# A change to a kernel

A Trainium2 kernel in Tile for eight cores. Each change is traced through the code before it is run; then its result is given, and at the end why.

## The inputs

From the reference program:

~~~python
kernel_name = 'mk_conv_attn_hybrid_d2_conv_nchw384_2a8d00'
~~~

The reference program's inputs, by name, type and shape, before any split over the cores:

~~~text
x: bfloat16 [8, 384, 32, 32]
L0_conv_qkv_w: bfloat16 [384, 1152]
L0_conv_qkv_b: bfloat16 [1152]
L0_conv_proj_w: bfloat16 [384, 384]
L0_conv_proj_b: bfloat16 [384]
L0_conv_mlp_w1: bfloat16 [2, 192]
L0_conv_mlp_b1: bfloat16 [192]
L0_conv_mlp_w2: bfloat16 [192, 8]
L0_conv_mlp_b2: bfloat16 [8]
L1_attn_qkv_w: bfloat16 [1152, 384]
L1_attn_proj_w: bfloat16 [384, 384]
L1_attn_proj_b: bfloat16 [384]
L1_ffn_W1: bfloat16 [1536, 384]
L1_ffn_b1: bfloat16 [1536]
L1_ffn_W2: bfloat16 [384, 1536]
L1_ffn_b2: bfloat16 [384]
~~~

## The kernel

This version passes the check below. Parts that the changes do not touch are left out, as marked.

~~~python
import math
from collections import deque
from contextlib import ExitStack
import numpy as np
import ml_dtypes
import concourse.bass as bass
import concourse.tile as tile
from concourse import mybir
from concourse.libnrt import PhysicalAddress
from concourse.replica_groups import get_dma_mask_from_physical, logical_to_physical_core_id
F32 = mybir.dt.float32
BF = mybir.dt.bfloat16
ALU = mybir.AluOpType
ACTF = mybir.ActivationFunctionType
AX = mybir.AxisListType
L = 128.0 - 1e-5
HOT = {(0, 1, 3), (1, 1, 2)}
BIG = 2.0**100
def input_shard_spec():
    return {"x": (("core_a", "core_b", "hbm"), None, None, None)}
def _consts():
    c = {}
    A = np.zeros((128, 3, 32), np.float32)
    AT = np.zeros((32, 3, 128), np.float32)
# ... lines 25 to 39 left out
    M = np.full((128, 2), BIG, np.float32)
# ... lines 41 to 49 left out
    for h in range(2):
        rows = slice(64 * h, 64 * h + 64)
        for t in range(4):
            i8[rows, t, 2 * t + h] = 1.0
# ... lines 54 to 57 left out
    g = np.zeros((2, 63, 64), np.float32)
    g[0] = np.arange(-31, 33)[None, :]
    g[1] = np.arange(-31, 32)[:, None]
    return c, b, g.reshape(2, 4032)
PE, ACT, DVE, POOL, SP = (
# ... lines 63 to 68 left out
OFF = dict(
    E=0, hid=32, xb=48, xg=54, xgr=150.25, grid=60, tabS=68, wqp=76.5, wq0=82.5, hold=32,
    w1n=132, wp1n=139, w1T=57.5, F1=48, F2=57, y1=66, t1b=66, tsq=72, xp=78,
    qT=90, kT=98, V0=106, O0=114, wp0n=122, OT0=126, t2=90, t2b=102, u=108, O1=114, tsq2=120,
    t1=132, V1=144, qk1=150.25, OT1=126, wp1T=162.25, AT=162.5, y2=132, res=144, rt2=150.25,
    GT1=0, f1n=6, f2n=15, GT2=24, ymx=26, ymn=27, gath=0,
)
def kernel(tc: tile.TileContext, ins: dict, outs: list) -> None:
    nc = tc.nc
    out = outs[0]
    V, S, P, T = nc.vector, nc.scalar, nc.gpsimd, nc.tensor
    es = ExitStack()
    AR = es.enter_context(tc.tile_pool(name="arena", bufs=1))
    K = es.enter_context(tc.tile_pool(name="keep", bufs=1))
    W = es.enter_context(tc.tile_pool(name="work", bufs=2))
    PT = es.enter_context(tc.tile_pool(name="pt", bufs=8))
    dram = es.enter_context(tc.tile_pool(name="dram", bufs=1, space=bass.MemoryType.DRAM))
    psS = es.enter_context(tc.tile_pool(name="psS", bufs=2, space=bass.MemoryType.PSUM))
    psA = es.enter_context(tc.tile_pool(name="psA", bufs=2, space=bass.MemoryType.PSUM))
    psM = es.enter_context(tc.tile_pool(name="psM", bufs=2, space=bass.MemoryType.PSUM))
    def big(nm, shape, dt):
        return AR.tile(shape, dt, name=nm, offset=int(OFF[nm] * 1024))
    def wf():
        return W.tile([128, 512], F32, name="wf", tag="wf", bufs=4)
    def wb():
        return W.tile([128, 512], BF, name="wb", tag="wb", bufs=8)
    def pm_():
        return psM.tile([128, 512], F32, name="pm")
    cf, cb, cg = _consts()
    def const(nm, arr, dt, eng):
        if dt == BF:
            arr = arr.astype(ml_dtypes.bfloat16)
        h = nc.inline_tensor(np.ascontiguousarray(arr))
        t = big(nm, list(arr.shape), dt) if nm in OFF else K.tile(list(arr.shape), dt, name="c_" + nm)
        eng.dma_start(out=t[:], in_=h[:, :])
        return t
    x = ins["x"].rearrange("o (t p) h w -> p (o t) (h w)", p=128)
    xb = big("xb", [128, 3, 1024], BF)
    for ct in range(3):
        nc.sync.dma_start(out=xb[:, ct, :], in_=x[:, ct, :])
    grid = const("grid", cg, BF, nc.scalar)
    w1m = K.tile([2, 192], BF, name="w1m")
    nc.scalar.dma_start(out=w1m[:], in_=ins["L0_conv_mlp_w1"][:, :])
    b1m = K.tile([128, 2], BF, name="b1m")
    b1v = ins["L0_conv_mlp_b1"].rearrange("(p o) -> p o", o=1)
    nc.scalar.dma_start(out=b1m[:, 0:1], in_=b1v[0:128, :])
    nc.scalar.dma_start(out=b1m[0:64, 1:2], in_=b1v[128:192, :])
    nc.scalar.dma_start(out=b1m[64:128, 1:2], in_=b1v[128:192, :])
    cA = const("A", cf["A"], F32, nc.scalar)
    cAT = const("AT", cf["AT"], F32, nc.scalar)
    wq0 = big("wq0", [128, 3, 1152], BF)
    for ct in range(3):
        nc.sync.dma_start(out=wq0[:, ct, :], in_=ins["L0_conv_qkv_w"].rearrange("(t p) o -> p t o", p=128)[:, ct, :])
    w2p = K.tile([128, 2, 32], BF, name="w2p")
    V.memset(w2p[:], 0.0)
    w2v = ins["L0_conv_mlp_w2"]
    nc.sync.dma_start(out=w2p[:, 0, 0:8], in_=w2v[0:128, :])
    nc.sync.dma_start(out=w2p[0:64, 1, 0:8], in_=w2v[128:192, :])
    nc.sync.dma_start(out=w2p[64:128, 1, 0:8], in_=w2v[128:192, :])
    b2m = K.tile([128, 1], BF, name="b2m")
    V.memset(b2m[:], 0.0)
    for g in range(4):
        nc.sync.dma_start(out=b2m[32 * g : 32 * g + 8, :], in_=ins["L0_conv_mlp_b2"].rearrange("(p o) -> p o", o=1))
    bq = K.tile([128, 8], BF, name="bq")
    V.memset(bq[:], 0.0)
    qkb = ins["L0_conv_qkv_b"]
    for h in range(2):
        nc.sync.dma_start(
            out=bq[64 * h : 64 * h + 48, :], in_=qkb[0:768].rearrange("(j h d) -> d h j", h=2, d=48)[:, h, :]
        )
    bv = K.tile([128, 3], BF, name="bv")
    nc.sync.dma_start(out=bv[:], in_=qkb[768:1152].rearrange("(t p) -> p t", p=128))
    cB = const("B", cb, BF, nc.sync)
    eye, cen = cB[:, 0:128], cB[:, 128:256]
    i8 = cB[:, 256:288].rearrange("p (t r) -> p t r", r=8)
    t8 = cB[:, 288:800].rearrange("p (t r) -> p t r", r=128)
    G1, G2 = cB[:, 800:860], cB[:, 860:875]
    wp0n = big("wp0n", [128, 3, 384], BF)
    nc.sync.dma_start(out=wp0n[:], in_=ins["L0_conv_proj_w"].rearrange("(t p) c -> p t c", p=128))
    bp0 = K.tile([128, 3], BF, name="bp0")
    nc.sync.dma_start(out=bp0[:], in_=ins["L0_conv_proj_b"].rearrange("(t p) -> p t", p=128))
    w1n = big("w1n", [128, 9, 384], BF)
    nc.sync.dma_start(out=w1n[:], in_=ins["L1_attn_qkv_w"].rearrange("(t p) c -> p t c", p=128))
    wp1n = big("wp1n", [128, 3, 384], BF)
    nc.sync.dma_start(out=wp1n[:], in_=ins["L1_attn_proj_w"].rearrange("(t p) c -> p t c", p=128))
    man = tc.manual_schedule(engines={PE, ACT, DVE, POOL})
    man.__enter__()
    st = K.tile([128, 3, 2, 6], F32, name="st")
    mv = K.tile([128, 3, 2], F32, name="mv")
    me = K.tile([128, 3, 2], F32, name="me")
    mhalf = K.tile([128, 4], F32, name="mhalf")
    P.memset(mhalf[:], -0.5)
    V1 = big("V1", [128, 8, 6, 65], BF)
    P.memset(V1[:, :, :, 64:65], 1.0)
    b1f = K.tile([128, 2], F32, name="b1f")
    P.tensor_copy(b1f[:], b1m[:])
    for ct in range(3):
        for hf in range(2):
            V.bn_stats(st[:, ct, hf, :], xb[:, ct, hf * 512 : hf * 512 + 512])
        V.bn_aggr(mv[:, ct, :], st[:, ct, :, :])
    V.tensor_copy(me[:, :, 0], mv[:, :, 0])
    V.tensor_tensor(me[:, :, 1], mv[:, :, 0], mv[:, :, 0], op=ALU.mult)
    V.tensor_tensor(me[:, :, 1], me[:, :, 1], mv[:, :, 1], op=ALU.add)
    hid = big("hid", [128, 6 * 1008], BF)
    def hidden(k):
        ps = psS.tile([128, 2, 512], F32, name="ps")
        for q in range(2):
            if k < 4:
                m0 = (2 * k + q) * 504
                T.matmul(ps[:, q, 0:504], w1m[:, 0:128], grid[:, m0 : m0 + 504], start=True, stop=True)
            else:
                for r in range(2):
                    m0 = r * 2016 + (2 * (k - 4) + q) * 504
                    T.matmul(
                        ps[64 * r : 64 * r + 64, q, 0:504], w1m[:, 128:192], grid[:, m0 : m0 + 504], start=True, stop=True
                    )
        S.activation(
            hid[:, k * 1008 : k * 1008 + 1008].rearrange("p (q n) -> p q n", q=2),
            ps[:, :, 0:504],
            ACTF.Gelu,
            bias=b1f[:, (0 if k < 4 else 1) : (1 if k < 4 else 2)],
            scale=1.0 / 31.0,
        )
    for k in range(3):
        hidden(k)
    pg = pm_()
    for ct in range(3):
        T.matmul(pg[0:32, 0:2], cA[:, ct * 32 : ct * 32 + 32], me[:, ct, :], start=ct == 0, stop=ct == 2)
    gs = K.tile([32, 2], F32, name="gs")
    gt = K.tile([32, 2], F32, name="gt")
    V.tensor_copy(gs[:], pg[0:32, 0:2])
    V.tensor_tensor(gt[:, 0:1], gs[:, 0:1], gs[:, 0:1], op=ALU.mult)
    V.tensor_tensor(gt[:, 0:1], gs[:, 1:2], gt[:, 0:1], op=ALU.subtract)
    V.tensor_scalar(gt[:, 0:1], gt[:, 0:1], 0.0, 1e-5, op0=ALU.max, op1=ALU.add)
    P.tensor_tensor(gt[:, 0:1], gt[:, 0:1], mhalf[0:32, 0:1], op=ALU.pow)
    V.scalar_tensor_tensor(gt[:, 1:2], gs[:, 0:1], -1.0, gt[:, 0:1], op0=ALU.mult, op1=ALU.mult)
    pg2 = pm_()
    for ct in range(3):
        T.matmul(pg2[:, 2 * ct : 2 * ct + 2], cAT[:, ct * 128 : ct * 128 + 128], gt[:], start=True, stop=True)
    sc = K.tile([128, 3, 2], F32, name="sc")
    V.tensor_copy(sc[:], pg2[:, 0:6].rearrange("p (t k) -> p t k", k=2))
    wqp = big("wqp", [128, 3, 8, 2, 64], BF)
    P.memset(wqp[:], 0.0)
    for ct in range(3):
        P.tensor_copy(wqp[:, ct, :, :, 0:48], wq0[:, ct, 0:768].rearrange("p (j h d) -> p j h d", h=2, d=48))
    bqf = K.tile([128, 8], F32, name="bqf")
    P.tensor_copy(bqf[:], bq[:])
    b2f = K.tile([128, 1], F32, name="b2f")
    P.tensor_copy(b2f[:], b2m[:])
    xg = big("xg", [128, 3, 1024], BF)
    xgr = big("xgr", [128, 3, 1024], BF)
    for ct in range(3):
        V.tensor_scalar(xg[:, ct, :], xb[:, ct, :], sc[:, ct, 0:1], sc[:, ct, 1:2], op0=ALU.mult, op1=ALU.add)
    for ct in range(3):
        V.tensor_scalar(
            xgr[:, ct, :].rearrange("p (y x) -> p y x", x=32),
            xb[:, ct, :].rearrange("p (y x) -> p y x", x=32)[:, :, ::-1],
            sc[:, ct, 0:1],
            sc[:, ct, 1:2],
            op0=ALU.mult,
            op1=ALU.add,
        )
    for k in range(3, 6):
        hidden(k)
    qT = big("qT", [128, 4, 1024], BF)
    kT = big("kT", [128, 4, 1024], BF)
    V0 = big("V0", [128, 8, 8, 49], BF)
    V.memset(V0[:, :, :, 48:49], 1.0)
    def l0_qk(j, hf, eng="v"):
        ps = pm_()
        for ct in range(3):
            T.matmul(
                ps[:],
                wqp[:, ct, j, :, :].rearrange("p h d -> p (h d)"),
                (xg if j < 4 else xgr)[:, ct, hf * 512 : hf * 512 + 512],
                start=ct == 0,
                stop=ct == 2,
            )
        if j < 4:
            dst = qT[:, j, :].rearrange("p (x y) -> p y x", y=32)[:, hf * 16 : hf * 16 + 16, :]
            V.tensor_scalar(dst, ps[:].rearrange("p (y x) -> p y x", x=32), bqf[:, j : j + 1], None, op0=ALU.add)
        else:
            V.tensor_scalar(kT[:, j - 4, hf * 512 : hf * 512 + 512], ps[:], bqf[:, j : j + 1], None, op0=ALU.add)
    def l0_v(kt):
        ps = pm_()
        for ct in range(3):
            T.matmul(
                ps[:, 0:384], xgr[:, ct, kt * 128 : kt * 128 + 128], wq0[:, ct, 768:1152], start=ct == 0, stop=ct == 2
            )
        V.tensor_copy(V0[:, kt, :, 0:48], ps[:, 0:384].rearrange("p (h d) -> p h d", d=48))
    l0_qk(0, 0)
    l0_qk(0, 1)
    l0_qk(4, 0)
    tabS = big("tabS", [128, 1008], BF)
    ps = psS.tile([128, 2, 512], F32, name="ps")
    for q in range(2):
        for g in range(4):
            m0 = (2 * g + q) * 504
            T.matmul(ps[32 * g : 32 * g + 32, q, 0:504], w2p[:, 0, :], hid[:, m0 : m0 + 504], start=True, stop=False)
        for g in range(4):
            r, c0 = g // 2, 4032 + ((2 * g + q) % 4) * 504
            rr = slice(64 * r, 64 * r + 64)
            T.matmul(ps[32 * g : 32 * g + 32, q, 0:504], w2p[rr, 1, :], hid[rr, c0 : c0 + 504], start=False, stop=True)
    S.preload_act_table_set("natural_log_exp_and_others")
    S.activation(tabS[:].rearrange("p (q n) -> p q n", q=2), ps[:, :, 0:504], ACTF.Exp, bias=b2f[:, 0:1])
    tab = dram.tile([8, 4032], BF, name="tab")
    for g in range(4):
        nc.sync.dma_start(out=tab[:, g * 1008 : g * 1008 + 1008], in_=tabS[32 * g : 32 * g + 8, :])
    E = big("E", [128, 8, 2048], BF)
    tap = tab[:]
    for h in range(8):
        for a in range(4):
            nc.sync.dma_start(
                out=E[32 * a : 32 * a + 32, h, 0:2044],
                in_=bass.AP(tap.tensor, tap.offset + h * 4032 + 3 - a, [[64, 32], [1, 2044]]),
            )
    E4 = E[:].rearrange("p h (x u) -> p h x u", u=64)
    cM = const("M", cf["M"], F32, nc.sync)
    vecs = K.tile([128, 24], BF, name="vecs")
    vecf = K.tile([128, 24], F32, name="vecf")
    nc.sync.dma_start(out=vecs[:, 0:3], in_=ins["L1_attn_proj_b"].rearrange("(t p) -> p t", p=128))
    nc.sync.dma_start(out=vecs[:, 3:15], in_=ins["L1_ffn_b1"].rearrange("(t p) -> p t", p=128))
    nc.sync.dma_start(out=vecs[:, 15:18], in_=ins["L1_ffn_b2"].rearrange("(t p) -> p t", p=128))
    bp1f, fb1f, fb2f = vecf[:, 0:3], vecf[:, 3:15], vecf[:, 15:18]
    ones = K.tile([128, 128], BF, name="ones")
    onesf = K.tile([1, 128], F32, name="onesf")
    eyef = K.tile([128, 128], F32, name="eyef")
    cb63 = K.tile([128, 1], F32, name="cb63")
    epst = K.tile([128, 1], F32, name="epst")
# ... lines 298 to 304 left out
    bp0f = K.tile([128, 3], F32, name="bp0f")
    def late_x():
        for ct in range(3):
            P.tensor_copy(
                xp[:, ct, :].rearrange("p (x y) -> p y x", y=32), xb[:, ct, :].rearrange("p (y x) -> p y x", x=32)
            )
        pb = pm_()
        for ct in range(3):
            for k in range(3):
                T.matmul(
                    pb[:, ct : ct + 1], wp0n[:, k, ct * 128 : ct * 128 + 128], bv[:, k : k + 1], start=k == 0, stop=k == 2
                )
        V.tensor_tensor(bp0f[:], pb[:, 0:3], bp0[:], op=ALU.add)
    w1T = big("w1T", [128, 3, 1152], BF)
    wp1T = big("wp1T", [128, 3, 384], BF)
    def l1_weights():
        rs = K.tile([128, 9], F32, name="w1rs")
        for j0 in range(0, 9, 3):
            def red(j0=j0):
                for j in range(j0, j0 + 3):
                    jk = wb()
                    S.activation(jk[:, 0:384], w1n[:, j, :], ACTF.Copy, scale=1.0 / 384, accum_out=rs[:, j : j + 1])
                for j in range(j0, j0 + 3):
                    P.tensor_scalar(w1n[:, j, :], w1n[:, j, :], rs[:, j : j + 1], 0.0, op0=ALU.subtract, op1=ALU.add)
            yield red
        for j0 in range(0, 9, 3):
            for ct in range(3):
                def tr(j0=j0, ct=ct):
                    ps = pm_()
                    for j in range(j0, j0 + 3):
                        T.matmul(
                            ps[:, (j - j0) * 128 : (j - j0) * 128 + 128],
                            w1n[:, j, ct * 128 : ct * 128 + 128],
                            cen if j < 6 else eye,
                            start=True,
                            stop=True,
                        )
                    V.tensor_copy(w1T[:, ct, j0 * 128 : j0 * 128 + 384], ps[:, 0:384])
                yield tr
        for ct in range(3):
            def trp(ct=ct):
                ps = pm_()
                for j in range(3):
                    T.matmul(
                        ps[:, j * 128 : j * 128 + 128], wp1n[:, j, ct * 128 : ct * 128 + 128], eye, start=True, stop=True
                    )
                V.tensor_copy(wp1T[:, ct, :], ps[:, 0:384])
# ... lines 352 to 361 left out
    class Block:
        def __init__(self, l, hf, p):
            self.l, self.hf, self.p = l, hf, p
            self.hs = slice(hf * 512, hf * 512 + 512)
            self.pt = {}
        def scores(self, kt, dst=None):
            k, q, o = (kT, qT, 0) if self.l == 0 else (qk1, qk1, 3)
            ps = psS.tile([128, 2, 512], F32, name="ps")
            for h in range(2):
                r = slice(64 * h, 64 * h + 64)
                T.matmul(
                    ps[:, h, :], k[r, o + self.p, kt * 128 : kt * 128 + 128], q[r, self.p, self.hs], start=True, stop=True
                )
            pt = PT.tile([128, 2, 512], BF, name="pt", tag="pt", bufs=8) if dst is None else dst
            S.activation(pt[:], ps[:], ACTF.Exp, scale=s0 if self.l == 0 else 0.125)
            self.pt[kt] = pt
        def emult(self, kt, eng):
            off = 28 - 4 * kt
            pt = self.pt[kt][:].rearrange("p h (x y) -> p h x y", y=32)
            eng.tensor_tensor(
                pt,
                pt,
                E4[:, 2 * self.p : 2 * self.p + 2, self.hf * 16 : self.hf * 16 + 16, off : off + 32],
                op=ALU.mult,
            )
        def pv(self, kt):
            pt = self.pt[kt]
            if kt == 0:
                n = 1 if self.l == 0 else 2
                self.acc = [psA.tile([128, 512], F32, name="acc") for r in range(n)]
            for h in range(2):
                for c in range(4):
                    if self.l == 0:
                        g = h * 4 + c
                        o, v = self.acc[0][:, g * 49 : g * 49 + 49], V0[:, kt, 2 * self.p + h, :]
                        first, last = g == 0, g == 7
                    else:
                        o, v = self.acc[h][:, c * 65 : c * 65 + 65], V1[:, kt, 2 * self.p + h, :]
                        first, last = c == 0, c == 3
                    T.matmul(
                        o, pt[:, h, c * 128 : c * 128 + 128], v, start=kt == 0 and first, stop=kt == 7 and last
                    )
        def finish(self):
            rc = W.tile([128, 8], F32, name="rc", bufs=3)
            if self.l == 0:
                a = self.acc[0][:, 0:392].rearrange("p (h c e) -> p h c e", h=2, e=49)
                V.reciprocal(rc[:], a[:, :, :, 48])
                V.tensor_tensor(
                    OT0[:, self.hf, :, self.p * 96 : self.p * 96 + 96].rearrange("p c (h d) -> p h c d", h=2),
                    a[:, :, :, 0:48],
                    rc[:].rearrange("p (h c) -> p h c", h=2).unsqueeze(3).to_broadcast([128, 2, 4, 48]),
                    op=ALU.mult,
                )
            else:
                for h in range(2):
                    a = self.acc[h][:, 0:260].rearrange("p (c e) -> p c e", e=65)
                    V.reciprocal(rc[:, 4 * h : 4 * h + 4], a[:, :, 64])
                    c0 = (2 * self.p + h) * 64
                    V.tensor_tensor(
                        OT1[:, self.hf, :, c0 : c0 + 64],
                        a[:, :, 0:64],
                        rc[:, 4 * h : 4 * h + 4].unsqueeze(2).to_broadcast([128, 4, 64]),
                        op=ALU.mult,
                    )
    def flip(l, hf, ct, eng="v"):
        OT, O = (OT0, O0) if l == 0 else (OT1, O1)
        ps = pm_()
        for c in range(4):
            T.matmul(
                ps[:, c * 128 : c * 128 + 128], OT[:, hf, c, ct * 128 : ct * 128 + 128], eye, start=True, stop=True
            )
        if eng == "v":
            V.tensor_copy(O[:, ct, hf * 512 : hf * 512 + 512], ps[:])
        else:
            S.activation(O[:, ct, hf * 512 : hf * 512 + 512], ps[:], ACTF.Copy)
    chain, back = deque(), []
    def drive(steps, pvs, post, rate):
        n, done, i = len(steps), 0, 0
        when = {}
        while i < n or done < len(pvs) or chain:
            if i < n:
                b, kt, dst = steps[i]
                b.scores(kt, dst)
                when[id(b), kt] = i
            for _ in range(2):
                if done < len(pvs):
                    b, kt, lag = pvs[done]
                    if (id(b), kt) in when and when[id(b), kt] + lag <= i:
                        b.pv(kt)
                        done += 1
                        if kt == 7:
                            b.finish()
                            key = (b.l, b.hf, b.p)
                            for f in post.get(key, []):
                                chain.append((i + (0 if key in HOT else 2), f))
            for _ in range(rate(i)):
                if chain and chain[0][0] <= i:
                    chain.popleft()[1]()
            live = [t for t in back if t[0] <= i]
            need = 0
            for j, t in enumerate(live):
                need = max(need, -(-(j + 1) // max(1, t[1] - i)))
            for t in live[:need]:
                t[2]()
                back.remove(t)
            if 1 <= i <= n and steps[i - 1][0].l == 0:
                b, kt, _ = steps[i - 1]
                b.emult(kt, P if i % 4 == 2 and i < 60 else V)
            i += 1
    def l0_proj(hf, ct):
        hs = slice(hf * 512, hf * 512 + 512)
        ps = pm_()
        for k in range(3):
            T.matmul(ps[:], wp0n[:, k, ct * 128 : ct * 128 + 128], O0[:, k, hs], start=k == 0, stop=k == 2)
        V.scalar_tensor_tensor(t1[:, ct, hs], ps[:], bp0f[:, ct : ct + 1], xp[:, ct, hs], op0=ALU.add, op1=ALU.add)
        if hf == 1:
            V.tensor_copy(t1b[:, ct, hs], t1[:, ct, hs])
        else:
            P.tensor_copy(t1b[:, ct, hs], t1[:, ct, hs])
        P.tensor_tensor(tsq[:, ct, hs], t1b[:, ct, hs], t1b[:, ct, hs], op=ALU.mult)
    def l1_qk(hf, js, fast):
        hs = slice(hf * 512, hf * 512 + 512)
        n = len(js)
        raws, sqs = [], []
        for j in js:
            def mm(j=j):
                ps = pm_()
                for ct in range(3):
                    T.matmul(ps[:], w1T[:, ct, j * 128 : j * 128 + 128], t1b[:, ct, hs], start=ct == 0, stop=ct == 2)
                raw, sq = wb(), wb()
                V.tensor_copy(raw[:], ps[:])
                if fast:
                    S.activation(sq[:], ps[:], ACTF.Square)
                else:
                    P.tensor_tensor(sq[:], raw[:], raw[:], op=ALU.mult)
                raws.append(raw)
                sqs.append(sq)
            yield mm
        r = W.tile([8, 512], BF, name="r8", bufs=2)
        def nrm():
            ps = pm_()
            for i in range(n):
                T.matmul(ps[0 : 2 * n, :], i8[:, i, 0 : 2 * n], sqs[i][:], start=i == 0, stop=i == n - 1)
            ln = W.tile([8, 512], F32, name="ln8", bufs=1)
            S.activation(ln[0 : 2 * n, :], ps[0 : 2 * n, :], ACTF.Ln)
            S.activation(r[0 : 2 * n, :], ln[0 : 2 * n, :], ACTF.Exp, bias=cb63[0 : 2 * n, 0:1], scale=-0.5)
        yield nrm
        for i, j in enumerate(js):
            def ap(i=i, j=j):
                bc = pm_()
                T.matmul(bc[:], t8[0 : 2 * n, i, :], r[0 : 2 * n, :], start=True, stop=True)
                V.tensor_tensor(qk1[:, j, hs], raws[i][:], bc[:], op=ALU.mult)
            yield ap
    def l1_v(hf):
        r1 = W.tile([128, 4], F32, name="r1", bufs=2)
        def stats():
            ps = pm_()
            for k in range(4):
                ks = slice((4 * hf + k) * 128, (4 * hf + k) * 128 + 128)
                for q, src in enumerate((t1b, tsq)):
                    for ct in range(3):
# ... lines 523 to 525 left out
            mm = W.tile([128, 4, 2], F32, name="mm")
            V.tensor_scalar(mm[:], ps[:, 0:8].rearrange("p (k q) -> p k q", q=2), 1.0 / 384, None, op0=ALU.mult)
            vr = W.tile([128, 4], F32, name="vr")
            V.tensor_tensor(vr[:], mm[:, :, 0], mm[:, :, 0], op=ALU.mult)
            V.tensor_tensor(vr[:], mm[:, :, 1], vr[:], op=ALU.subtract)
            V.tensor_scalar(vr[:], vr[:], 0.0, None, op0=ALU.max)
            S.activation(vr[:], vr[:], ACTF.Ln, bias=epst[:, 0:1])
            S.activation(r1[:], vr[:], ACTF.Exp, scale=-0.5)
        yield stats
        for k in range(4):
# ... lines 536 to 553 left out
            yield vk
    def mk(f, *a):
        return lambda: f(*a)
    t2 = big("t2", [128, 3, 1024], F32)
# ... lines 558 to 560 left out
    def l1_proj(hf, ct):
        hs = slice(hf * 512, hf * 512 + 512)
        ps = pm_()
        for p in range(3):
            T.matmul(ps[:], wp1T[:, p, ct * 128 : ct * 128 + 128], O1[:, p, hs], start=p == 0, stop=p == 2)
        V.scalar_tensor_tensor(t2[:, ct, hs], ps[:], bp1f[:, ct : ct + 1], t1[:, ct, hs], op0=ALU.add, op1=ALU.add)
        if hf == 0:
            P.tensor_copy(t2b[:, ct, hs], t2[:, ct, hs])
            P.tensor_tensor(tsq2[:, ct, hs], t2b[:, ct, hs], t2b[:, ct, hs], op=ALU.mult)
        else:
            S.activation(t2b[:, ct, hs], t2[:, ct, hs], ACTF.Copy)
            S.activation(tsq2[:, ct, hs], t2[:, ct, hs], ACTF.Square)
    def ln2(hf):
        hs = slice(hf * 512, hf * 512 + 512)
        mn, rr, vr = wf(), wf(), wf()
# ... lines 576 to 589 left out
        for ct in range(3):
            def b(ct=ct):
                df = wf()
                P.tensor_tensor(df[:], t2[:, ct, hs], mn[:], op=ALU.subtract)
                V.tensor_tensor(u[:, ct, hs], df[:], rr[:], op=ALU.mult)
# ... lines 595 to 597 left out
    def ffn_weights():
# ... lines 599 to 604 left out
        for (wn, nt, nf, fw, G, GT, mask, dst, cnt, nm) in (
            (f1n, 12, 384, 384, G1, cGT1, cM[:, 0:1], F1, 307 * 384, "1"),
            (f2n, 3, 1536, 512, G2, cGT2, cM[:, 1:2], F2, 76 * 1536, "2"),
        ):
            gm = K.tile([5, 1], F32, name="gm" + nm)
            mt = K.tile([128, nt], F32, name="mt" + nm)
# ... lines 611 to 629 left out
                def dif(k0=k0, step=step, wn=wn, mt=mt, nt=nt, mask=mask):
                    for k in range(k0, k0 + step):
                        P.tensor_scalar(
                            wn[:, k, :],
                            wn[:, k, :],
                            mask if k == nt - 1 else BIG,
                            mt[:, k : k + 1],
                            op0=ALU.mult,
                            op1=ALU.add,
                        )
                yield dif
            for k0 in range(0, nt, 4):
                kn = min(4, nt - k0)
                for c in range(nf // 128):
                    def tr(c=c, k0=k0, kn=kn, wn=wn, dst=dst):
                        ps = pm_()
                        for k in range(kn):
                            T.matmul(
                                ps[:, k * 128 : k * 128 + 128],
                                wn[:, k0 + k, c * 128 : c * 128 + 128],
                                eye,
                                start=True,
                                stop=True,
                            )
                        V.tensor_scalar(
                            dst[:, c, k0 * 128 : (k0 + kn) * 128],
                            ps[:, 0 : kn * 128],
                            1.0,
                            -1.0,
                            op0=ALU.min,
                            op1=ALU.max,
                        )
                    yield tr
    y1 = big("y1", [128, 12, 1024], BF)
    y1m = K.tile([128, 26], F32, name="y1m")
# ... lines 665 to 667 left out
    def ymset():
        P.memset(ymx[:], 0.0)
        P.memset(ymn[:], 0.0)
    def ffn1(hf, o):
        hs = slice(hf * 512, hf * 512 + 512)
        ps = pm_()
        for ct in range(3):
            T.matmul(ps[:], F1[:, ct, o * 128 : o * 128 + 128], u[:, ct, hs], start=ct == 0, stop=ct == 2)
        if hf == 0 or o % 4 == 3:
            V.tensor_scalar(
                y1[:, o, hs],
                ps[:],
                fb1f[:, o : o + 1],
                None,
                op0=ALU.add,
                op1=ALU.max,
                accum_out=y1m[:, 12 * hf + o : 12 * hf + o + 1],
            )
        else:
            S.activation(y1[:, o, hs], ps[:], ACTF.Identity, bias=fb1f[:, o : o + 1])
            V.tensor_tensor(ymx[:], ymx[:], y1[:, o, hs], op=ALU.max)
        V.tensor_tensor(ymn[:], ymn[:], y1[:, o, hs], op=ALU.min)
    back.append((0, 3, mk(l0_qk, 4, 1)))
    for kt in range(8):
        back.append((0, kt + 4, mk(l0_v, kt)))
    for p in range(1, 4):
        for j, hf in ((p, 0), (p + 4, 0), (p + 4, 1), (p, 1)):
            back.append((0, 8 * p + (4 if (j, hf) == (p + 4, 1) else 0), mk(l0_qk, j, hf)))
    back.append((0, 33, late_x))
    for f in l1_weights():
        back.append((6, 36, f))
    back.sort(key=lambda t: t[1])
    b0 = {(hf, p): Block(0, hf, p) for hf in range(2) for p in range(4)}
    b1 = {(hf, p): Block(1, hf, p) for hf in range(2) for p in range(3)}
    hold = big("hold", [128, 8, 2, 512], BF)
    steps = [(b0[hf, p], kt, None) for hf in range(2) for p in range(4) for kt in range(8)]
    for p in range(3):
        for kt in range(4):
            steps.append((b1[0, p], kt, None if p == 0 else hold[:, 4 * p - 4 + kt, :, :]))
    steps += [(b1[0, p], kt, None) for p in range(3) for kt in range(4, 8)]
    steps += [(b1[1, p], kt, None) for p in range(3) for kt in range(8)]
    pvs = [(b0[hf, p], kt, 2 if (hf, p) == (1, 3) and kt > 3 else 4) for hf in range(2) for p in range(4) for kt in range(8)]
    pvs += [(b1[hf, p], kt, 2) for hf in range(2) for p in range(3) for kt in range(8)]
    post = {
        (0, 0, 1): [mk(flip, 0, 0, 0)],
        (0, 0, 2): [mk(flip, 0, 0, 1)],
        (0, 0, 3): [mk(flip, 0, 0, 2)]
        + [mk(l0_proj, 0, ct) for ct in range(3)]
        + list(l1_qk(0, [0, 3], False))
        + list(l1_v(0))
        + list(l1_qk(0, [1, 4], False))
        + list(l1_qk(0, [2, 5], False)),
        (0, 1, 1): [mk(flip, 0, 1, 0)],
        (0, 1, 2): [mk(flip, 0, 1, 1)],
        (0, 1, 3): [mk(flip, 0, 1, 2)]
        + [mk(l0_proj, 1, ct) for ct in range(3)]
        + list(l1_qk(1, [3], True))
        + list(l1_qk(1, [4, 5], True))
        + list(l1_v(1)),
        (1, 0, 0): [mk(flip, 1, 0, 0)],
        (1, 0, 1): [mk(flip, 1, 0, 1)],
        (1, 0, 2): [mk(flip, 1, 0, 2)]
        + [mk(l1_proj, 0, ct) for ct in range(3)]
        + list(ln2(0))
        + [mk(ffn1, 0, o) for o in range(12)],
        (1, 1, 0): [mk(flip, 1, 1, 0)],
        (1, 1, 1): [mk(flip, 1, 1, 1)],
        (1, 1, 2): [mk(flip, 1, 1, 2, "s")]
        + [mk(l1_proj, 1, ct) for ct in range(3)]
        + list(ln2(1))
        + [mk(ffn1, 1, o) for o in range(12)],
    }
    for f in l1_qk(1, [0, 1, 2], False):
        back.append((74, 87, f))
    back.append((74, 80, ymset))
    for k, f in enumerate(ffn_weights()):
        back.append((74, 92 if k < 14 else 110, f))
    back.sort(key=lambda t: t[1])
    drive(steps, pvs, post, lambda i: 2 if 64 <= i < 80 else 1 if i < 112 else 40)
    def gamma(mx, n, nm):
        g1 = K.tile([128, 1], F32, name=nm + "1")
        V.tensor_reduce(g1[:], mx[:, 0:n], axis=AX.X, op=ALU.max)
        ps = pm_()
        T.transpose(ps[0:1, 0:128], g1[:], eyef[:])
        g2 = K.tile([1, 4], F32, name=nm + "2")
        V.tensor_reduce(g2[:, 0:1], ps[0:1, 0:128], axis=AX.X, op=ALU.max)
        V.tensor_scalar(g2[:, 1:2], g2[:, 0:1], 1e-5, 1.0 / 128.0, op0=ALU.add, op1=ALU.mult)
        V.reciprocal(g2[:, 0:1], g2[:, 1:2])
        V.tensor_scalar(g2[:, 2:3], g2[:, 1:2], -L, None, op0=ALU.mult)
        V.tensor_scalar(g2[:, 1:2], g2[:, 1:2], L, None, op0=ALU.mult)
        ps = pm_()
        T.matmul(ps[:, 0:3], onesf[:], g2[:, 0:3], start=True, stop=True)
        g = K.tile([128, 3], F32, name=nm)
        V.tensor_copy(g[:], ps[:, 0:3])
# ... lines 762 to 766 left out
    for ct in range(2):
        tt = psS.tile([128, 2, 512], F32, name="ps")
        for hf in range(2):
            y2p[ct, hf] = tt[:, hf, :]
    for hf in range(2):
        y2p[2, hf] = psA.tile([128, 512], F32, name="acc")[:]
# ... lines 773 to 775 left out
        for ct in range(3):
# ... lines 777 to 785 left out
    y2m = K.tile([128, 6], F32, name="y2m")
    for ct in range(3):
        for hf in range(2):
# ... lines 789 to 796 left out
    for ct in range(3):
# ... lines 798 to 843 left out
~~~

## The check

Each version is built for the chip and then run in the instruction-level simulator with its race detector on. The run must end, and the outputs must be finite and agree with the reference within bounds. A version can fail by a data race, a semaphore race, a deadlock, NaN or inf, wrong values, a read of memory that it has not written, or a refusal by the build. The simulator fills memory that was never written with NaN and refuses most reads of bytes that still belong to an earlier tile. Tile gives a tile its slot at its first write; tiles of one tag take their slots in the order in which the code first writes them, while other ready work may be reordered; a deadlock over slots is found when the kernel is built.

## Change 1, to the kernel above

~~~diff
--- before.py
+++ after.py
@@ -102,23 +102,25 @@
         t = big(nm, list(arr.shape), dt) if nm in OFF else K.tile(list(arr.shape), dt, name="c_" + nm)
         eng.dma_start(out=t[:], in_=h[:, :])
         return t
-    x = ins["x"].rearrange("o (t p) h w -> p (o t) (h w)", p=128)
-    xb = big("xb", [128, 3, 1024], BF)
-    for ct in range(3):
-        nc.sync.dma_start(out=xb[:, ct, :], in_=x[:, ct, :])
+    S.preload_act_table_set("gelu_and_others")
     grid = const("grid", cg, BF, nc.scalar)
     w1m = K.tile([2, 192], BF, name="w1m")
     nc.scalar.dma_start(out=w1m[:], in_=ins["L0_conv_mlp_w1"][:, :])
     b1m = K.tile([128, 2], BF, name="b1m")
     b1v = ins["L0_conv_mlp_b1"].rearrange("(p o) -> p o", o=1)
+    x = ins["x"].rearrange("o (t p) h w -> p (o t) (h w)", p=128)
+    xb = big("xb", [128, 3, 1024], BF)
+    nc.sync.dma_start(out=xb[:, 0, :], in_=x[:, 0, :])
     nc.scalar.dma_start(out=b1m[:, 0:1], in_=b1v[0:128, :])
+    nc.sync.dma_start(out=xb[:, 1, :], in_=x[:, 1, :])
     nc.scalar.dma_start(out=b1m[0:64, 1:2], in_=b1v[128:192, :])
     nc.scalar.dma_start(out=b1m[64:128, 1:2], in_=b1v[128:192, :])
-    cA = const("A", cf["A"], F32, nc.scalar)
-    cAT = const("AT", cf["AT"], F32, nc.scalar)
+    nc.sync.dma_start(out=xb[:, 2, :], in_=x[:, 2, :])
     wq0 = big("wq0", [128, 3, 1152], BF)
     for ct in range(3):
         nc.sync.dma_start(out=wq0[:, ct, :], in_=ins["L0_conv_qkv_w"].rearrange("(t p) o -> p t o", p=128)[:, ct, :])
+    cA = const("A", cf["A"], F32, nc.gpsimd)
+    cAT = const("AT", cf["AT"], F32, nc.gpsimd)
     w2p = K.tile([128, 2, 32], BF, name="w2p")
     V.memset(w2p[:], 0.0)
     w2v = ins["L0_conv_mlp_w2"]
@@ -136,41 +138,31 @@
         nc.sync.dma_start(
             out=bq[64 * h : 64 * h + 48, :], in_=qkb[0:768].rearrange("(j h d) -> d h j", h=2, d=48)[:, h, :]
         )
-    bv = K.tile([128, 3], BF, name="bv")
-    nc.sync.dma_start(out=bv[:], in_=qkb[768:1152].rearrange("(t p) -> p t", p=128))
     cB = const("B", cb, BF, nc.sync)
     eye, cen = cB[:, 0:128], cB[:, 128:256]
     i8 = cB[:, 256:288].rearrange("p (t r) -> p t r", r=8)
     t8 = cB[:, 288:800].rearrange("p (t r) -> p t r", r=128)
     G1, G2 = cB[:, 800:860], cB[:, 860:875]
+    bv = K.tile([128, 3], BF, name="bv")
+    w1n = big("w1n", [128, 9, 384], BF)
+    nc.sync.dma_start(out=w1n[:], in_=ins["L1_attn_qkv_w"].rearrange("(t p) c -> p t c", p=128))
     wp0n = big("wp0n", [128, 3, 384], BF)
     nc.sync.dma_start(out=wp0n[:], in_=ins["L0_conv_proj_w"].rearrange("(t p) c -> p t c", p=128))
+    nc.sync.dma_start(out=bv[:], in_=qkb[768:1152].rearrange("(t p) -> p t", p=128))
     bp0 = K.tile([128, 3], BF, name="bp0")
     nc.sync.dma_start(out=bp0[:], in_=ins["L0_conv_proj_b"].rearrange("(t p) -> p t", p=128))
-    w1n = big("w1n", [128, 9, 384], BF)
-    nc.sync.dma_start(out=w1n[:], in_=ins["L1_attn_qkv_w"].rearrange("(t p) c -> p t c", p=128))
     wp1n = big("wp1n", [128, 3, 384], BF)
     nc.sync.dma_start(out=wp1n[:], in_=ins["L1_attn_proj_w"].rearrange("(t p) c -> p t c", p=128))
     man = tc.manual_schedule(engines={PE, ACT, DVE, POOL})
     man.__enter__()
-    st = K.tile([128, 3, 2, 6], F32, name="st")
-    mv = K.tile([128, 3, 2], F32, name="mv")
-    me = K.tile([128, 3, 2], F32, name="me")
     mhalf = K.tile([128, 4], F32, name="mhalf")
     P.memset(mhalf[:], -0.5)
+    wqp = big("wqp", [128, 3, 8, 2, 64], BF)
+    P.memset(wqp[:], 0.0)
     V1 = big("V1", [128, 8, 6, 65], BF)
     P.memset(V1[:, :, :, 64:65], 1.0)
-    b1f = K.tile([128, 2], F32, name="b1f")
-    P.tensor_copy(b1f[:], b1m[:])
-    for ct in range(3):
-        for hf in range(2):
-            V.bn_stats(st[:, ct, hf, :], xb[:, ct, hf * 512 : hf * 512 + 512])
-        V.bn_aggr(mv[:, ct, :], st[:, ct, :, :])
-    V.tensor_copy(me[:, :, 0], mv[:, :, 0])
-    V.tensor_tensor(me[:, :, 1], mv[:, :, 0], mv[:, :, 0], op=ALU.mult)
-    V.tensor_tensor(me[:, :, 1], me[:, :, 1], mv[:, :, 1], op=ALU.add)
     hid = big("hid", [128, 6 * 1008], BF)
-    def hidden(k):
+    for k in range(6):
         ps = psS.tile([128, 2, 512], F32, name="ps")
         for q in range(2):
             if k < 4:
@@ -186,35 +178,36 @@
             hid[:, k * 1008 : k * 1008 + 1008].rearrange("p (q n) -> p q n", q=2),
             ps[:, :, 0:504],
             ACTF.Gelu,
-            bias=b1f[:, (0 if k < 4 else 1) : (1 if k < 4 else 2)],
+            bias=b1m[:, (0 if k < 4 else 1) : (1 if k < 4 else 2)],
             scale=1.0 / 31.0,
         )
-    for k in range(3):
-        hidden(k)
+    st = K.tile([128, 3, 2, 6], F32, name="st")
+    mv = K.tile([128, 3, 2], F32, name="mv")
+    ms = K.tile([128, 3], F32, name="ms")
+    for ct in range(3):
+        for hf in range(2):
+            V.bn_stats(st[:, ct, hf, :], xb[:, ct, hf * 512 : hf * 512 + 512])
+        V.bn_aggr(mv[:, ct, :], st[:, ct, :, :])
+    V.tensor_tensor(ms[:], mv[:, :, 0], mv[:, :, 0], op=ALU.mult)
     pg = pm_()
     for ct in range(3):
-        T.matmul(pg[0:32, 0:2], cA[:, ct * 32 : ct * 32 + 32], me[:, ct, :], start=ct == 0, stop=ct == 2)
-    gs = K.tile([32, 2], F32, name="gs")
-    gt = K.tile([32, 2], F32, name="gt")
-    V.tensor_copy(gs[:], pg[0:32, 0:2])
-    V.tensor_tensor(gt[:, 0:1], gs[:, 0:1], gs[:, 0:1], op=ALU.mult)
-    V.tensor_tensor(gt[:, 0:1], gs[:, 1:2], gt[:, 0:1], op=ALU.subtract)
-    V.tensor_scalar(gt[:, 0:1], gt[:, 0:1], 0.0, 1e-5, op0=ALU.max, op1=ALU.add)
-    P.tensor_tensor(gt[:, 0:1], gt[:, 0:1], mhalf[0:32, 0:1], op=ALU.pow)
-    V.scalar_tensor_tensor(gt[:, 1:2], gs[:, 0:1], -1.0, gt[:, 0:1], op0=ALU.mult, op1=ALU.mult)
+        T.matmul(pg[0:32, 0:2], cA[:, ct * 32 : ct * 32 + 32], mv[:, ct, :], start=ct == 0, stop=False)
+    for ct in range(3):
+        T.matmul(pg[0:32, 1:2], cA[:, ct * 32 : ct * 32 + 32], ms[:, ct : ct + 1], start=False, stop=ct == 2)
+    gt = K.tile([32, 3], F32, name="gt")
+    V.tensor_copy(gt[:, 1:2], pg[0:32, 0:1])
+    V.scalar_tensor_tensor(gt[:, 2:3], gt[:, 1:2], gt[:, 1:2], pg[0:32, 1:2], op0=ALU.mult, op1=ALU.subtract)
+    V.tensor_scalar(gt[:, 2:3], gt[:, 2:3], -1.0, 0.0, op0=ALU.mult, op1=ALU.max)
+    V.tensor_scalar(gt[:, 2:3], gt[:, 2:3], 1e-5, None, op0=ALU.add)
+    P.tensor_tensor(gt[:, 0:1], gt[:, 2:3], mhalf[0:32, 0:1], op=ALU.pow)
+    V.scalar_tensor_tensor(gt[:, 1:2], gt[:, 1:2], -1.0, gt[:, 0:1], op0=ALU.mult, op1=ALU.mult)
+    for ct in range(3):
+        V.tensor_copy(wqp[:, ct, :, :, 0:48], wq0[:, ct, 0:768].rearrange("p (j h d) -> p j h d", h=2, d=48))
     pg2 = pm_()
     for ct in range(3):
-        T.matmul(pg2[:, 2 * ct : 2 * ct + 2], cAT[:, ct * 128 : ct * 128 + 128], gt[:], start=True, stop=True)
+        T.matmul(pg2[:, 2 * ct : 2 * ct + 2], cAT[:, ct * 128 : ct * 128 + 128], gt[:, 0:2], start=True, stop=True)
     sc = K.tile([128, 3, 2], F32, name="sc")
     V.tensor_copy(sc[:], pg2[:, 0:6].rearrange("p (t k) -> p t k", k=2))
-    wqp = big("wqp", [128, 3, 8, 2, 64], BF)
-    P.memset(wqp[:], 0.0)
-    for ct in range(3):
-        P.tensor_copy(wqp[:, ct, :, :, 0:48], wq0[:, ct, 0:768].rearrange("p (j h d) -> p j h d", h=2, d=48))
-    bqf = K.tile([128, 8], F32, name="bqf")
-    P.tensor_copy(bqf[:], bq[:])
-    b2f = K.tile([128, 1], F32, name="b2f")
-    P.tensor_copy(b2f[:], b2m[:])
     xg = big("xg", [128, 3, 1024], BF)
     xgr = big("xgr", [128, 3, 1024], BF)
     for ct in range(3):
@@ -228,8 +221,30 @@
             op0=ALU.mult,
             op1=ALU.add,
         )
-    for k in range(3, 6):
-        hidden(k)
+    tabS = big("tabS", [128, 1008], BF)
+    ps = psS.tile([128, 2, 512], F32, name="ps")
+    for q in range(2):
+        for g in range(4):
+            m0 = (2 * g + q) * 504
+            T.matmul(ps[32 * g : 32 * g + 32, q, 0:504], w2p[:, 0, :], hid[:, m0 : m0 + 504], start=True, stop=False)
+        for g in range(4):
+            r, c0 = g // 2, 4032 + ((2 * g + q) % 4) * 504
+            rr = slice(64 * r, 64 * r + 64)
+            T.matmul(ps[32 * g : 32 * g + 32, q, 0:504], w2p[rr, 1, :], hid[rr, c0 : c0 + 504], start=False, stop=True)
+    S.preload_act_table_set("natural_log_exp_and_others")
+    S.activation(tabS[:].rearrange("p (q n) -> p q n", q=2), ps[:, :, 0:504], ACTF.Exp, bias=b2m[:, 0:1])
+    tab = dram.tile([8, 4032], BF, name="tab")
+    for g in range(4):
+        nc.sync.dma_start(out=tab[:, g * 1008 : g * 1008 + 1008], in_=tabS[32 * g : 32 * g + 8, :])
+    E = big("E", [128, 8, 2048], BF)
+    tap = tab[:]
+    for h in range(8):
+        for a in range(4):
+            nc.sync.dma_start(
+                out=E[32 * a : 32 * a + 32, h, 0:2044],
+                in_=bass.AP(tap.tensor, tap.offset + h * 4032 + 3 - a, [[64, 32], [1, 2044]]),
+            )
+    E4 = E[:].rearrange("p h (x u) -> p h x u", u=64)
     qT = big("qT", [128, 4, 1024], BF)
     kT = big("kT", [128, 4, 1024], BF)
     V0 = big("V0", [128, 8, 8, 49], BF)
@@ -246,9 +261,9 @@
             )
         if j < 4:
             dst = qT[:, j, :].rearrange("p (x y) -> p y x", y=32)[:, hf * 16 : hf * 16 + 16, :]
-            V.tensor_scalar(dst, ps[:].rearrange("p (y x) -> p y x", x=32), bqf[:, j : j + 1], None, op0=ALU.add)
+            V.tensor_scalar(dst, ps[:].rearrange("p (y x) -> p y x", x=32), bq[:, j : j + 1], None, op0=ALU.add)
         else:
-            V.tensor_scalar(kT[:, j - 4, hf * 512 : hf * 512 + 512], ps[:], bqf[:, j : j + 1], None, op0=ALU.add)
+            V.tensor_scalar(kT[:, j - 4, hf * 512 : hf * 512 + 512], ps[:], bq[:, j : j + 1], None, op0=ALU.add)
     def l0_v(kt):
         ps = pm_()
         for ct in range(3):
@@ -259,30 +274,6 @@
     l0_qk(0, 0)
     l0_qk(0, 1)
     l0_qk(4, 0)
-    tabS = big("tabS", [128, 1008], BF)
-    ps = psS.tile([128, 2, 512], F32, name="ps")
-    for q in range(2):
-        for g in range(4):
-            m0 = (2 * g + q) * 504
-            T.matmul(ps[32 * g : 32 * g + 32, q, 0:504], w2p[:, 0, :], hid[:, m0 : m0 + 504], start=True, stop=False)
-        for g in range(4):
-            r, c0 = g // 2, 4032 + ((2 * g + q) % 4) * 504
-            rr = slice(64 * r, 64 * r + 64)
-            T.matmul(ps[32 * g : 32 * g + 32, q, 0:504], w2p[rr, 1, :], hid[rr, c0 : c0 + 504], start=False, stop=True)
-    S.preload_act_table_set("natural_log_exp_and_others")
-    S.activation(tabS[:].rearrange("p (q n) -> p q n", q=2), ps[:, :, 0:504], ACTF.Exp, bias=b2f[:, 0:1])
-    tab = dram.tile([8, 4032], BF, name="tab")
-    for g in range(4):
-        nc.sync.dma_start(out=tab[:, g * 1008 : g * 1008 + 1008], in_=tabS[32 * g : 32 * g + 8, :])
-    E = big("E", [128, 8, 2048], BF)
-    tap = tab[:]
-    for h in range(8):
-        for a in range(4):
-            nc.sync.dma_start(
-                out=E[32 * a : 32 * a + 32, h, 0:2044],
-                in_=bass.AP(tap.tensor, tap.offset + h * 4032 + 3 - a, [[64, 32], [1, 2044]]),
-            )
-    E4 = E[:].rearrange("p h (x u) -> p h x u", u=64)
     cM = const("M", cf["M"], F32, nc.sync)
     vecs = K.tile([128, 24], BF, name="vecs")
     vecf = K.tile([128, 24], F32, name="vecf")
@@ -323,9 +314,9 @@
             def red(j0=j0):
                 for j in range(j0, j0 + 3):
                     jk = wb()
-                    S.activation(jk[:, 0:384], w1n[:, j, :], ACTF.Copy, scale=1.0 / 384, accum_out=rs[:, j : j + 1])
+                    S.activation(jk[:, 0:384], w1n[:, j, :], ACTF.Copy, scale=-1.0 / 384, accum_out=rs[:, j : j + 1])
                 for j in range(j0, j0 + 3):
-                    P.tensor_scalar(w1n[:, j, :], w1n[:, j, :], rs[:, j : j + 1], 0.0, op0=ALU.subtract, op1=ALU.add)
+                    P.tensor_scalar(w1n[:, j, :], w1n[:, j, :], 1.0, rs[:, j : j + 1], op0=ALU.mult, op1=ALU.add)
             yield red
         for j0 in range(0, 9, 3):
             for ct in range(3):
@@ -436,13 +427,14 @@
             S.activation(O[:, ct, hf * 512 : hf * 512 + 512], ps[:], ACTF.Copy)
     chain, back = deque(), []
     def drive(steps, pvs, post, rate):
-        n, done, i = len(steps), 0, 0
+        n, done, i, mul = len(steps), 0, 0, 0
         when = {}
         while i < n or done < len(pvs) or chain:
             if i < n:
                 b, kt, dst = steps[i]
                 b.scores(kt, dst)
-                when[id(b), kt] = i
+                if b.l == 1:
+                    when[id(b), kt] = i
             for _ in range(2):
                 if done < len(pvs):
                     b, kt, lag = pvs[done]
@@ -464,9 +456,12 @@
             for t in live[:need]:
                 t[2]()
                 back.remove(t)
-            if 1 <= i <= n and steps[i - 1][0].l == 0:
-                b, kt, _ = steps[i - 1]
-                b.emult(kt, P if i % 4 == 2 and i < 60 else V)
+            for _ in range(2):
+                if mul < i and mul < n and steps[mul][0].l == 0 and i >= 5:
+                    b, kt, _ = steps[mul]
+                    b.emult(kt, P if mul % 4 == 1 and 12 < mul < 58 else V)
+                    when[id(b), kt] = i
+                    mul += 1
             i += 1
     def l0_proj(hf, ct):
         hs = slice(hf * 512, hf * 512 + 512)
@@ -493,7 +488,7 @@
                 if fast:
                     S.activation(sq[:], ps[:], ACTF.Square)
                 else:
-                    P.tensor_tensor(sq[:], raw[:], raw[:], op=ALU.mult)
+                    V.tensor_tensor(sq[:], raw[:], raw[:], op=ALU.mult)
                 raws.append(raw)
                 sqs.append(sq)
             yield mm
@@ -706,7 +701,7 @@
             steps.append((b1[0, p], kt, None if p == 0 else hold[:, 4 * p - 4 + kt, :, :]))
     steps += [(b1[0, p], kt, None) for p in range(3) for kt in range(4, 8)]
     steps += [(b1[1, p], kt, None) for p in range(3) for kt in range(8)]
-    pvs = [(b0[hf, p], kt, 2 if (hf, p) == (1, 3) and kt > 3 else 4) for hf in range(2) for p in range(4) for kt in range(8)]
+    pvs = [(b0[hf, p], kt, 1 if (hf, p) == (1, 3) and kt > 3 else 3 if (hf, p) != (0, 0) else 1) for hf in range(2) for p in range(4) for kt in range(8)]
     pvs += [(b1[hf, p], kt, 2) for hf in range(2) for p in range(3) for kt in range(8)]
     post = {
         (0, 0, 1): [mk(flip, 0, 0, 0)],
~~~

### Trace

1. The hunks in order.
- The table preload `"gelu_and_others"` goes first. The `xb` loads are unrolled among the scalar-queue loads, and `cA`, `cAT` move to the gpsimd queue.
- `bv`, `w1n` and `wp0n` loads are reordered. `me` and `b1f` go, and the `wqp` memset moves up.
- `hidden(k)` becomes one loop over `k` 0..5 with bias `b1m` (bf16). Group statistics use `mv` plus a new `ms`, accumulated in one `pg` bank. `gt` becomes `[32, 3]`. The `wqp` copies go to Vector, and `bqf`, `b2f` go.
- The `tabS`/`tab`/`E` block moves ahead of `l0_qk`, using one `psS` tile.
- `l0_qk` takes scalars from `bq` (bf16).
- `red` changes sign and form on `w1n`.
- `drive` gets a `mul` counter: `emult` starts at `i >= 5`, up to two per trip, and sets `when` for layer 0.
- The square in `l1_qk` goes to Vector.
- The lags in `pvs` become 1 for block (0,0), 3 for the others, and 1 for the tail of (1,3).

2. Loads. Does anything read a moved tile before its DMA is issued? `cA` and `cAT` are both first read by the group matmuls, which come after. `bv` is first read in `late_x`. `xb[:, 0..2, :]` are all written before `V.bn_stats`. `grid` is loaded before the first hidden matmul. Each of these readers follows its writer in program order, so Tile gives it a wait. SBUF-side shapes are unchanged.

3. Arena. `wqp` takes 3*8*2*64*2 = 6144 bytes at 76.5 KiB, up to 82.5, where `wq0` begins. Is anything earlier alive there? `tabS` ends at 68 + 1.97 KiB and `grid` at 67.875. The memset covers the whole tile, and the three `V.tensor_copy(wqp[:, ct, :, :, 0:48], ...)` follow it and precede `l0_qk`. `E` occupies 0..32 and `hid` starts at 32, so the earlier E loads overwrite nothing live.

4. Group statistics. The matmuls with `mv[:, ct, :]` put the mean in column 0 and the variance in column 1, with `start=ct == 0`. The `ms` matmuls into column 1 use `start=False`. After the first matmul the written bits of both columns are set, and the Trainium skill's PSUM page says a matmul without the first flag adds where the bit is set. Column 1 becomes E[var] + E[mean²], as `me[:, :, 1]` was. Then `gt2 = mean*mean - pg1`, times -1, max 0, plus 1e-5: the old variance. `gt0` is its -0.5 power and `gt1 = -mean*gt0`. The `scalar_tensor_tensor` has one tensor input in PSUM and one in SBUF, which is allowed. The pow on `P` touches SBUF only. Values agree.

5. bf16 scalars. Is `bq[:, j : j + 1]` legal in `V.tensor_scalar`? The Trainium skill's VectorE page says a `[P, 1]` scalar is read at its own dtype, bf16 included. For ScalarE the skill allows per-partition SBUF pointers as bias but does not state their dtype, so `bias=b1m[...]` and `bias=b2m[:, 0:1]` keep a small chance of a refusal. Their bytes are all written: `b1m` column 0 fully, column 1 by two halves, and `b2m` by memset plus DMA.

6. `red`. Before: w - sum/384. After: `accum_out` holds -sum/384 and the operation is w*1.0 + rs. Same result.

7. The moved table block. `hid` is complete after trip k = 5, and the block reads all six chunks afterwards. It takes one `psS` tile, released after the Exp, and six earlier `ps` tiles each have their reader before the next reuse. No slot wait points forward.

8. `drive`, product and PV order. For layer 0, `when` is now set only in the `mul` loop at the end of a trip.
- i = 0..4: scores of steps 0..4, no products.
- i = 5: score 5, then products 0 and 1, `when` = 5.
- i = 6: `when + 1 <= 6`, so `pv` 0 and 1; products 2, 3.
- i = 7: `pv` 2, 3; products 4, 5.
- i = 8: `pv` 4, 5; products 6, 7.
- i = 9: `pv` 6, 7 and `finish`; product 8.
- Middle, s = 20: product at i = 21, lag 3, `pv` at 24, equal to the old s + 4.
- Last, s = 63: product at 64, lag 1, `pv` at 65, as before.

Is `pt` over its 8 buffers? At i = 6 the score makes 7 live tiles, then two are consumed; at i = 7 the peak is 6. It fits. Chain starts are unchanged because block (0,0) has no entry in `post`. The live `wb` counts therefore stay as they were.

9. Who writes `V0[:, kt, :, 0:48]` before these earlier `pv` calls? Only `l0_v(kt)`, which sits in `back` and runs after the PVs in each trip. The sorted list begins qk(4,1):3, v0:4, v1:5, v2:6, v3:7, v4:8, qk(1,0):8, qk(5,0):8, qk(1,1):8, v5:9, v6:10, v7:11, qk(5,1):12.
- i = 0: nine entries fall due by 8, ceil(9/8) = 2, so qk(4,1) and v0 run.
- i = 1: seven entries due in 7 trips and eleven due in 11, so one runs: v1.
- i = 2, 3, 4: v2, v3, v4.
- i = 5: qk(1,0).
- i = 6: 15 old entries remain and `l1_weights` joins with 3 + 9 + 3 = 15 printed closures. ceil(30/30) = 1, so qk(5,0).
- i = 7: qk(1,1).
- i = 8: v5. i = 9: v6. i = 10: v7.

10. Comparison. Formerly `pv` 5, 6, 7 ran at i = 9, 10, 11, each one trip after its `l0_v`. Now `pv(5)` runs at i = 8 ahead of v5 in that same trip, `pv(6)` at 9 ahead of v6, and `pv(7)` at 9 with v7 only at 10. The operand is `V0[:, kt, 2 * self.p + h, :]`, 49 columns. `V.memset(V0[:, :, :, 48:49], 1.0)` writes only the last. Columns 0..47 for kt = 5 have no writer yet in program order, so no wait can protect the read. The bytes at 106..112.1 KiB have no earlier user either, so they are unwritten.

11. Does this hang on the partly hidden end of `l1_weights`? If one more closure were there, ceil(31/30) = 2 would run qk(5,0) and qk(1,1) at i = 6, v5 at 7, v6 at 8 and v7 at 9. The PVs precede `back`, so `pv(7)` at i = 9 would still read before v7. The finding stands in both cases.

12. Square on Vector. `raw` and `sq` are SBUF bf16 written and read within the same closure, on one engine with Tile's dependency. It closes.

13. Weighing. The premature read of `V0` is fixed by Python-level emission order under `manual_schedule`, so it is met on every schedule. The first one is the moving operand of `pv(5)` in block (0,0). NaN would follow into `acc`, but the unwritten read comes first. The bf16 ScalarE bias is only a possible refusal. The forecast is a failure through a read of memory never written.

Verdict before the run: it reads memory that it has not written, or goes out of bounds (chance of passing: 5 in 100).

### Result

The version read memory that it had not written, or went out of bounds.

~~~text
concourse.bass_interp.WorkerFailure: Worker process crashed during simulation: 1 (exit code 1), 2 (exit code 1), 3 (exit code 1), 4 (exit code 1), 5 (exit code 1), 6 (exit code 1), 7 (exit code 1), 8 (exit code 1)
Worker 1 raised RuntimeError: Attempt to read data for sbuf tensor V0_310 (id: 37) accessed memory that's partially uninitialized
(The other workers' errors are in this exception's `raised`, and on stderr.)
~~~

## Trying a fix

Steps 9 and 10 found it: `V0_310` is tile `V0`, partially uninitialized because only column 48 is written for kt = 5 when `pv(5)` reads it. A repair must emit `l0_v` 5 by trip 7 and 6, 7 by trip 8; earlier `back` deadlines keep the new lags.

~~~diff
--- before.py
+++ after.py
@@ -685,5 +685,5 @@
     back.append((0, 3, mk(l0_qk, 4, 1)))
     for kt in range(8):
-        back.append((0, kt + 4, mk(l0_v, kt)))
+        back.append((0, min(kt + 4, 8 + kt // 6), mk(l0_v, kt)))
     for p in range(1, 4):
         for j, hf in ((p, 0), (p + 4, 0), (p + 4, 1), (p, 1)):
~~~

The deadlines become 4, 5, 6, 7, 8, 8, 9, 9. Recounted, `l0_v` 5, 6 and 7 run at trips 3, 7 and 8, before their reads at 8, 9 and 9; `l0_qk(4, 1)` stays at trip 0, and `l0_qk(1, 0)` and `l0_qk(5, 0)` run at trips 4 and 5, before step 8. No space is added and each closure empties its own PSUM tile. Left is some fault later in the altered `drive` order that the early stop hid. Chance of passing: 88 in 100.

The patched version passed the check.

The run confirms that the earlier deadlines put every `l0_v` before its first reader, and that no later fault shows in this check; the patched version was not run on a chip. It cures the fault and gives up no part of the change. "A repair must emit" holds only while the PVs stay at trips 8 and 9: a lag of 3 for block (0,0) would also order them, at the cost of those early PVs.

## Why change 1 failed

The deciding rule is program order: Tile can make a read wait only for a write that the code emits before it. What protected these lines before the change was the lag of 4, which put `pv` 5 to 7 at trips 9 to 11, each one trip after its writer. A chip would be harmed too: the matmuls would consume leftover SBUF bytes as V.

The trace in hindsight. The forecast was right and reached the real cause. Steps 8 to 10 decided it: the product and PV trips, the need counts of `back` and the order inside a trip all recount the same. Step 12 is loose in one detail: only `raw` is read by the square in the same closure. `sq` is read later by the matmul in `nrm`, and `raw` again in `ap`. Those reads are still emitted after their writers, so the step's conclusion stands.

Step 11 covers only one hidden closure in `l1_weights`. With two more, ceil(32/30) and ceil(30/29) would bring v5 and v6 to i = 7 and v7 to i = 8, and the reads would be safe. The failing run rules that out, so the finding leaned slightly on left-out lines. The message names the tile but no chunk: that `pv(5)` reads first, in steps 10 and 13 and in the fix, holds if no closure is hidden; with one, the first unwritten read would be that of `pv(7)`.

Step 5 left a doubt over a bf16 bias on ScalarE. The patched version keeps `bias=b1m[...]` and `bias=b2m[:, 0:1]` and passes, so the doubt is settled for build and simulator.

To carry over. When a change makes a consumer run earlier in a hand-driven schedule such as `drive`, recompute the trip of every producer held in a deadline list, and check which of the two is emitted first within the same trip.
